# A change to a kernel

A Trainium2 kernel in raw Bass. Each change is traced through the code before it is run; then its result is given, and at the end why.

## The inputs

From the reference program:

~~~python
kernel_name = 'mk_seq_preln_d1_jaxref_r8_66da82'
_drawn_inputs = setup_inputs
def setup_inputs(seed: int=0):
    np.random.seed(seed)
    _w = jnp.asarray
    def _L0_attn_setup():
        import jax, jax.numpy as jnp
        import numpy as np
        key = jax.random.key(seed)
        ks = jax.random.split(key, 6)
        Bsz, S, H, N = (4, 512, 128, 32)
        return {'x': jax.random.normal(ks[0], (Bsz, S, H), jnp.float32), 'A': jax.random.normal(ks[1], (N, N), jnp.float32) * 0.01, 'Bm': jax.random.normal(ks[2], (N, N), jnp.float32) * 0.01, 'C': jax.random.normal(ks[3], (H, N), jnp.float32) * 0.01, 'D': jnp.full((H,), 0.01, jnp.float32), 'W_in': jax.random.normal(ks[4], (N, H), jnp.float32) / np.sqrt(H).astype(np.float32), 'b_in': jnp.zeros((N,), jnp.float32)}
    _L0_attn_in = _L0_attn_setup()
    def _L0_ffn_setup():
        import jax, jax.numpy as jnp
        import numpy as np
        D_MODEL = 128
        NUM_EXPERTS = 8
        HIDDEN = 512
        TOP_K = 2
        key = jax.random.key(seed)
        ks = jax.random.split(key, 6)
        x = jax.random.normal(ks[0], (2, 128, D_MODEL), dtype=jnp.float32)
        gate_w = jax.random.normal(ks[1], (NUM_EXPERTS, D_MODEL), dtype=jnp.float32) * (1.0 / np.sqrt(D_MODEL))
        w1 = jax.random.normal(ks[2], (NUM_EXPERTS, HIDDEN, D_MODEL), dtype=jnp.float32) * (1.0 / np.sqrt(D_MODEL))
        b1 = jax.random.normal(ks[3], (NUM_EXPERTS, HIDDEN), dtype=jnp.float32) * 0.01
        w2 = jax.random.normal(ks[4], (NUM_EXPERTS, D_MODEL, HIDDEN), dtype=jnp.float32) * (1.0 / np.sqrt(HIDDEN))
        b2 = jax.random.normal(ks[5], (NUM_EXPERTS, D_MODEL), dtype=jnp.float32) * 0.01
        return {'x': x, 'gate_w': gate_w, 'w1': w1, 'b1': b1, 'w2': w2, 'b2': b2}
    _L0_ffn_in = _L0_ffn_setup()
    _d = {'L0_attn_x': _L0_attn_in['x'], 'L0_attn_A': _L0_attn_in['A'], 'L0_attn_Bm': _L0_attn_in['Bm'], 'L0_attn_C': _L0_attn_in['C'], 'L0_attn_D': _L0_attn_in['D'], 'L0_attn_W_in': _L0_attn_in['W_in'], 'L0_attn_b_in': _L0_attn_in['b_in'], 'L0_ffn_gate_w': _L0_ffn_in['gate_w'], 'L0_ffn_w1': _L0_ffn_in['w1'], 'L0_ffn_b1': _L0_ffn_in['b1'], 'L0_ffn_w2': _L0_ffn_in['w2'], 'L0_ffn_b2': _L0_ffn_in['b2']}
    _x0 = _d['L0_attn_x']
    _d['L0_attn_x'] = jax.random.normal(jax.random.fold_in(jax.random.key(seed), 1), (16, 256, 128), dtype=_x0.dtype)
    del _x0
    return _d
def setup_inputs(seed=0):
    import zlib
    import numpy as np
    out = dict(_drawn_inputs(seed))
    spreads = {'L0_attn_D': (0.009999999776482582, 0.6), 'L0_attn_b_in': (0.0, 0.8)}
    factors = {'L0_attn_A': 8.0,
     'L0_attn_Bm': 3.528,
     'L0_attn_C': 3.329,
     'L0_attn_W_in': 3.179,
     'L0_ffn_b1': 8.0,
     'L0_ffn_b2': 8.0}
    for name, (base, spread) in spreads.items():
        noise = np.random.default_rng([zlib.crc32(name.encode()), seed]).standard_normal(out[name].shape)
        drawn = base * np.exp(spread * noise) if base else spread * noise
        out[name] = jnp.asarray(drawn.astype(out[name].dtype))
    for name, factor in factors.items():
        out[name] = (out[name] * factor).astype(out[name].dtype)
    return out
~~~

## The kernel

This version passes the check below. Parts that the changes do not touch are left out, as marked.

~~~python
import concourse.bass as bass
from concourse import mybir
from contextlib import ExitStack
FP32 = mybir.dt.float32
ALU = mybir.AluOpType
ACT = mybir.ActivationFunctionType
AX = mybir.AxisListType
P = 128
D = 128
N = 32
J = 4
TILES = 8
COLS = TILES * J
SEQ_CHUNKS = 64
SEQS = 2
GE = 32
G = 4
DOUBLINGS = 6
E = 8
HID = 512
HC = HID // P
EPS = 1e-5
HALVES = 2
HT = TILES // HALVES
SCANBANK = (4, 5)
YBANKS = (6, 7, 4)
GATEBANK = (5, 7)
TOKENS = TILES * J * P
TOP = 2
B = 2 * P
UB = B // P
NB = (TOP * TOKENS + E * (B - 1)) // B
NU = NB * UB
ROW = D + E
WST = HID + HC * D + HC + 1
RING = 6
LOOPED = (NB - 2) // RING * RING
HALF = TOKENS // 2
PACK1, PACK2 = {}, {}
for _pack, _parts in ((PACK1, (("bdA", P), ("bdAT", P), ("Istack", N), ("Bm", N), ("W_in", D), ("b_in", 1), ("quadrant", G))),
                      (PACK2, (("bdC", J * D), ("gateT", GE), ("Dbc", D)))):
    _at = 0
    for _name, _n in _parts:
        _pack[_name] = slice(_at, _at + _n)
        _at += _n
    _pack["all"] = slice(0, _at)
CH = 8
BATCHES = TOP * COLS // CH
ACT_BATCHES = (1, 3, 5)
FP16 = mybir.dt.float16
BF16 = mybir.dt.bfloat16
I32 = mybir.dt.int32
def build(nc, x, pack1, pack2, wall, xg, out):
    ctx = ExitStack()
    with ctx:
        def sb(name, shape, dt=FP32):
            return ctx.enter_context(nc.sbuf_tensor(name, shape, dt))
        def sem(name):
            return ctx.enter_context(nc.semaphore(name))
        bank = [ctx.enter_context(nc.psum_tensor(f"bank{k}", [P, 512], FP32)) for k in range(8)]
        x_sb = sb("x_sb", [P, TILES, J, D])
        p1 = sb("p1", [P, PACK1["all"].stop])
        p2 = sb("p2", [P, PACK2["all"].stop])
        w_sb = sb("w_sb", [P, E, WST])
        Bm_sb, Win_sb, bin_sb = (p1[0:N, PACK1[k]] for k in ("Bm", "W_in", "b_in"))
        Istack, gateT_sb, bdC = p1[:, PACK1["Istack"]], p2[:, PACK2["gateT"]], p2[:, PACK2["bdC"]]
        ident = sb("ident", [P, P])
        eiota = sb("eiota", [P, COLS, E])
        lower = sb("lower", [P, P], BF16)
        ones = sb("ones", [P, P], BF16)
        restart = sb("restart", [P, E, COLS])
        steps = sb("steps", [P, E, TOKENS // B])
        biota = sb("biota", [1, NB, E])
# ... lines 74 to 81 left out
        BA = sb("BA", [N, 2 * J - 1, N])
# ... lines 83 to 93 left out
        xd = sb("xd", [P, TILES, J, D])
        xh = sb("xh", [P, TILES, J, ROW])
        xhT = sb("xhT", [D, TILES, J, P])
        hfull = sb("hfull", [P, TILES, P])
# ... lines 98 to 120 left out
        R = sb("R", [P, BATCHES, P, CH], FP16)
        O1 = sb("O1", [P, 2, NU, CH], FP16)
        O = sb("O", [P, BATCHES, NU, CH], FP16)
        dc = sb("dc", [P, 3, NU])
        idx = sb("idx", [P, NU], I32)
        xr = sb("xr", [P, RING, UB, ROW])
        xgT = sb("xgT", [D, 2, B])
        wst = sb("wst", [P, 2, WST])
# ... lines 129 to 136 left out
        s_id = sem("s_id")
        s_ident = sem("s_ident")
        s_zpad = sem("s_zpad")
        s_pe = sem("s_pe")
        s_set = sem("s_set")
        s_v = sem("s_v")
        s_st = sem("s_st")
        s_var = sem("s_var")
        s_sd = sem("s_sd")
        s_rs = sem("s_rs")
        s_nv = sem("s_nv")
        s_na = sem("s_na")
        s_np = sem("s_np")
        s_T = sem("s_T")
        s_xhT = sem("s_xhT")
        s_H = sem("s_H")
        s_e = [sem(f"s_e{h}") for h in range(HALVES)]
        s_sc = [sem(f"s_sc{h}") for h in range(HALVES)]
        s_carry = sem("s_carry")
        s_Cor = sem("s_Cor")
        s_cor = sem("s_cor")
        s_hf = sem("s_hf")
        s_y = sem("s_y")
        s_xd = sem("s_xd")
        s_x2 = sem("s_x2")
        s_g = sem("s_g")
        s_gT = sem("s_gT")
        s_lg = sem("s_lg")
        s_exp = sem("s_exp")
        s_lgm = sem("s_lgm")
        s_zero = sem("s_zero")
        s_both = sem("s_both")
        s_rank = sem("s_rank")
        s_share = sem("s_share")
        s_sum = sem("s_sum")
        s_total = sem("s_total")
        s_inv = sem("s_inv")
        s_res = sem("s_res")
        s_rows = sem("s_rows")
        s_R = sem("s_R")
        s_O1 = sem("s_O1")
        s_O = sem("s_O")
        s_Oa = sem("s_Oa")
        s_idx = sem("s_idx")
        s_be = sem("s_be")
        s_dec = sem("s_dec")
        s_gat = [sem(f"s_gat{k}") for k in range(RING)]
        s_tx = sem("s_tx")
        s_xgT = sem("s_xgT")
# ... lines 186 to 194 left out
        x_v = x.rearrange("(i q j) d -> q i (j d)", q=P, j=J)
        out_v = out[0:TOKENS, :].rearrange("(i q j) d -> i q (j d)", q=P, j=J)
        xg_v = xg[0:TOKENS, :].rearrange("(i q j) w -> i q j w", q=P, j=J)
        CONSTS = 3 + 10 + 2
        def norm_split(layer, i):
            if layer == 0:
                return (2 if i < HT else 3), J
            return (0, 3) if i < HT else (3, J)
        def normalised(engine, layer, i):
            engine.wait_ge(s_na, TILES * layer + i + 1)
            if norm_split(layer, i)[0]:
                engine.wait_ge(s_nv, (TILES - HT) * layer + i + 1)
            if norm_split(layer, i)[1] < J:
                engine.wait_ge(s_np, i + 1)
        def made_before(engine, t):
            n = sum(a <= t for a in ACT_BATCHES)
            if t in ACT_BATCHES:
                engine.wait_ge(s_Oa, n)
            else:
                engine.wait_ge(s_O, t + 1 - n)
        def scattered(k, turn=0):
            return 16 * UB * (turn * (RING // 2) + k // 2 + 2)
        @block.sync
        def _(sp):
            for h in range(HT):
                sp.dma_start(x_sb[:, 2 * h:2 * h + 2, :, :].rearrange("q i j d -> q i (j d)"),
                             x_v[:, 2 * h:2 * h + 2, :]).then_inc(s_x[h], 16)
            sp.dma_start(w_sb[:, :, :], wall).then_inc(s_w, 16)
            with sp.Fori(0, TILES) as i:
                sp.wait_ge(s_x2, i + 1)
                sp.dma_start(out_v[bass.ds(i, 1)].rearrange("a q n -> q (a n)"),
                             x_sb[:, bass.ds(i, 1), :, :].rearrange("q a j d -> q (a j d)")).then_inc(s_res, 16)
            for i in range(TILES):
                normalised(sp, 1, i)
                sp.dma_start(xg_v[i, :, :, 0:D], xh[:, i, :, 0:D]).then_inc(s_rows, 16)
            sp.wait_ge(s_share, 1)
            for i in range(TILES):
                sp.dma_start(xg_v[i, :, :, D:ROW], xh[:, i, :, D:ROW]).then_inc(s_rows, 16)
        @block.gpsimd
        def _(pool):
            nc.gpsimd.memset(ident[:], 0.0).then_inc(s_id, 1)
            pool.wait_ge(s_id, 1)
            nc.gpsimd.affine_select(out=ident[:], in_=ident[:], compare_op=ALU.not_equal, fill=1.0, base=0,
                                    pattern=[[-1, P]], channel_multiplier=1).then_inc(s_ident, 1)
            pool.wait_ge(s_p2, 16)
            for i in range(TILES):
                pool.wait_ge(s_x[i // 2], 16)
                nc.gpsimd.tensor_tensor(xd[:, i, :, :], x_sb[:, i, :, :],
                                        p2[:, PACK2["Dbc"]].unsqueeze(1).to_broadcast([P, J, D]),
                                        ALU.add).then_inc(s_xd, 1)
            nc.gpsimd.memset(zrow[:], 0.0).then_inc(s_zero, 1)
            pool.wait_ge(s_zero, 1)
            for u in range(UB):
                past = TOKENS + P * u
                nc.gpsimd.dma_start(out[past:past + P, :], zrow[:, 0:D]).then_inc(s_sca[0], 16)
                nc.gpsimd.dma_start(xg[past:past + P, :], zrow[:, :]).then_inc(s_sca[1], 16)
# ... lines 251 to 253 left out
            def count(dst, pattern, base=0, q=0):
                nc.gpsimd.iota(dst, pattern, base=base, channel_multiplier=q,
                               allow_small_or_imprecise_dtypes=True).then_inc(s_const, 1)
            count(eiota[:], [[0, COLS], [-1, E]], base=E)
            count(steps[:], [[0, E], [B, TOKENS // B]])
# ... lines 259 to 268 left out
            nc.gpsimd.affine_select(out=restart[:], in_=restart[:], compare_op=ALU.not_equal, fill=0.0, base=0,
                                    pattern=[[0, E], [1, COLS]], channel_multiplier=0).then_inc(s_const, 1)
            pool.wait_ge(s_rs, HALVES + 1)
            for i in range(HT):
                for j in range(norm_split(1, i)[1], J):
# ... lines 274 to 276 left out
                last.then_inc(s_np, 1)
            pool.wait_ge(s_exp, HALVES)
            made = [0]
            def made_by(ins):
                made[0] += 1
                ins.then_inc(s_sum, 1)
                pool.wait_ge(s_sum, made[0])
            def total(a):
                w = E // 2
                while w:
                    made_by(nc.gpsimd.tensor_tensor(sums[:, :, 0:w], a[:, :, 0:w], a[:, :, w:2 * w], ALU.add))
                    a, w = sums, w // 2
            def over(n):
                pool.wait_ge(s_inv, n + 1)
                return inv[:, n, :].unsqueeze(2).to_broadcast([P, COLS, E])
            total(ex)
            nc.gpsimd.tensor_copy(inv[:, 2, :], sums[:, :, 0]).then_inc(s_total, 1)
            made_by(nc.gpsimd.tensor_tensor(prob[:, :, :], ex[:, :, :], over(0), ALU.mult))
            pool.wait_ge(s_both, HALVES)
            made_by(nc.gpsimd.tensor_tensor(prob[:, :, :], prob[:, :, :], both[:, :, :], ALU.mult))
            total(prob)
# ... lines 298 to 300 left out
            def gather(b):
                if b >= RING:
                    pool.wait_ge(s_ys, b - RING + 1)
                for u in range(UB):
                    nc.gpsimd.indirect_dma_start(
                        out=xr[:, b % RING, u, :], out_offset=None, in_=xg,
                        in_offset=bass.IndirectOffsetOnAxis(ap=idx[:, UB * b + u:UB * b + u + 1], axis=0),
                    ).then_inc(s_gat[b % RING], 16)
            def scatter(b):
                pool.wait_ge(s_ys, b + 1)
                pool.wait_ge(s_sca[(b + 1) % 2], scattered(b - 1))
                for u in range(UB):
                    nc.gpsimd.indirect_dma_start(
                        out=out, in_=ys[:, b % 2, u, :], in_offset=None, compute_op=ALU.add,
                        out_offset=bass.IndirectOffsetOnAxis(ap=idx[:, UB * b + u:UB * b + u + 1], axis=0),
                    ).then_inc(s_sca[b % 2], 16)
            pool.wait_ge(s_dec, 1)
            pool.wait_ge(s_rows, 16 * 2 * TILES)
            pool.wait_ge(s_sca[1], 16 * UB)
            for b in range(RING - 1):
                gather(b)
            pool.wait_ge(s_res, 16 * TILES)
            for b in range(NB):
                if b + RING - 1 < NB:
# ... lines 325 to 329 left out
        def _(act):
            act.dma_start(p1[:, :], pack1).then_inc(s_p1, 16)
            act.dma_start(p2[:, :], pack2).then_inc(s_p2, 16)
            nc.scalar.activation(warm[:, :], nc.const_aps.tensor(1.0, (P, 1), FP32), ACT.Sqrt)
            def copy(dst, src, after):
                act.wait_ge(s_pe, after)
                return nc.scalar.activation(dst, src, ACT.Identity)
            def square(k):
                copy(sq[:, k, :, :], bank[6 + (k + 1) % 2][:, 0:2 * P], 5 + k).then_inc(s_set, 1)
            def root(n):
                c = slice(n % HALVES * HT * J, (n % HALVES + 1) * HT * J)
                act.wait_ge(s_var, n + 1)
                nc.scalar.activation(sd[:, c], var[:, c], ACT.Sqrt).then_inc(s_sd, 1)
            def normalise(layer, i):
                act.wait_ge(s_rs, HALVES * layer + i // HT + 1)
                for j in range(*norm_split(layer, i)):
                    c = J * i + j
                    last = nc.scalar.activation(xh[:, i, j, 0:D], x_sb[:, i, j, :], ACT.Identity,
                                                bias=nmr[:, c:c + 1], scale=rs[:, c:c + 1])
                last.then_inc(s_na, 1)
            def transposed(layer, i):
                act.wait_ge(s_T, TILES * layer + i + 1)
                nc.scalar.activation(xhT[:, i, :, :], bank[i % 2][:, :], ACT.Identity).then_inc(s_xhT, 1)
            def gates(h):
                act.wait_ge(s_g, HT * (h + 1))
                nc.scalar.activation(gT[:, h, :], bank[GATEBANK[h]][:, :], ACT.Identity).then_inc(s_gT, 1)
            copy(pw[:, 2, :, :], bank[7][:, 0:2 * P], 1).then_inc(s_set, 1)
            copy(pw[:, 3:5, :, :], bank[6][:, :], 2).then_inc(s_set, 1)
            root(0)
            act.wait_ge(s_zpad, 1)
            copy(BA[:, J - 1:, :], bank[7][0:N, 0:P], 3).then_inc(s_set, 1)
            normalise(0, 0)
            copy(Gst[:, J - 1:, :], bank[6][:, 0:P], 4).then_inc(s_set, 1)
            normalise(0, 1)
            transposed(0, 0)
            normalise(0, 2)
            transposed(0, 1)
            normalise(0, 3)
            root(1)
            transposed(0, 2)
            transposed(0, 3)
            normalise(0, 4)
            normalise(0, 5)
            copy(hbias[:, :], bank[6][:, P:P + 1], 5).then_inc(s_set, 1)
            square(1)
            for i in range(4, 6):
                transposed(0, i)
                normalise(0, i + 2)
            square(2)
            transposed(0, 6)
            square(3)
            transposed(0, 7)
            square(4)
            square(5)
            for h in range(HALVES):
                act.wait_ge(s_cor, h + 1)
                nc.scalar.activation(hfull[:, h * HT:(h + 1) * HT, :], bank[2 + h][:, :], ACT.Identity,
                                     bias=hbias[:, :]).then_inc(s_hf, 1)
            root(2)
            normalise(1, 0)
            for i in range(1, HT):
                normalise(1, i)
                transposed(1, i - 1)
            root(3)
            transposed(1, HT - 1)
            normalise(1, HT)
            gates(0)
            for i in range(HT + 1, TILES):
                normalise(1, i)
                transposed(1, i - 1)
            transposed(1, TILES - 1)
            gates(1)
            for h in range(HALVES):
                act.wait_ge(s_lgm, h + 1)
                c = slice(h * HT * J, (h + 1) * HT * J)
                nc.scalar.activation(ex[:, c, :], lg[:, c, :], ACT.Exp).then_inc(s_exp, 1)
            def stage(b, k):
                e = nc.scalar.value_load(bexp_i[0:1, bass.ds(b, 1)], min_val=0, max_val=E - 1)
                nc.scalar.activation(wst[:, k % 2, :], w_sb[:, bass.ds(e, 1), :].rearrange("p a n -> p (a n)"),
                                     ACT.Identity).then_inc(s_wst, 1)
            def hidden(b, k):
                for c in range(HC):
                    act.wait_ge(s_up, HC * b + c + 1)
                    nc.scalar.activation(hsb[:, c, :], bank[c][:, 0:B], ACT.Relu,
                                         bias=wst[:, k % 2, WST - 1 - HC + c:WST - HC + c]).then_inc(s_h, 1)
            act.wait_ge(s_const, CONSTS)
            for t in ACT_BATCHES:
                act.wait_ge(s_O1, t + 1)
                for c in range(CH):
                    n = (t * CH + c) % COLS
                    last = nc.scalar.activation(O[:, t, :, c], O1[:, t % 2, :, c], ACT.Copy, scale=number32[:, n:n + 1])
                last.then_inc(s_Oa, 1)
            act.wait_ge(s_w, 16)
            act.wait_ge(s_be, 1)
            stage(0, 0)
            stage(1, 1)
            act.wait_ge(s_wst, 2)
            hidden(0, 0)
            with act.Fori(0, LOOPED // RING) as turn:
                for k in range(RING):
                    b = RING * turn + k
                    hidden(b + 1, k + 1)
                    act.wait_ge(s_yT, b + 1)
                    stage(b + 2, k)
                    act.wait_ge(s_wst, b + 3)
            for b in range(LOOPED, NB):
                if b + 1 < NB:
                    hidden(b + 1, b + 1)
                if b + 2 < NB:
                    act.wait_ge(s_yT, b + 1)
                    stage(b + 2, b)
                    act.wait_ge(s_wst, b + 3)
        @block.vector
        def _(dve):
            chain = [0]
            def link(ins):
                chain[0] += 1
                ins.then_inc(s_v, 1)
                dve.wait_ge(s_v, chain[0])
            def wide(a, n=E):
                return a.unsqueeze(2).to_broadcast([P, a.shape[1], n])
            nc.vector.memset(BA[:, 0:J - 1, :], 0.0)
            nc.vector.memset(Gst[:, 0:J - 1, :], 0.0).then_inc(s_zpad, 1)
            link(nc.vector.memset(ebuf[:], 0.0))
            def statistics(i):
                for j in range(J):
                    last = nc.vector.bn_stats(stats[:, J * i + j, :], x_sb[:, i, j, :])
                last.then_inc(s_st, 1)
            def variance(n):
                c = slice(n % HALVES * HT * J, (n % HALVES + 1) * HT * J)
                even, odd = stats[:, c, 0:3], stats[:, c, 3:6]
                dve.wait_ge(s_st, HT * (n + 1))
                nc.vector.tensor_tensor(mean[:, c], even[:, :, 1], odd[:, :, 1], ALU.add)
                nc.vector.tensor_tensor(tn[:, c], even[:, :, 1], odd[:, :, 1], ALU.subtract)
                link(nc.vector.tensor_tensor(var[:, c], even[:, :, 2], odd[:, :, 2], ALU.add))
                nc.vector.tensor_scalar(mean[:, c], mean[:, c], 0.5, None, ALU.mult)
                link(nc.vector.tensor_tensor(tn[:, c], tn[:, c], tn[:, c], ALU.mult))
                link(nc.vector.tensor_scalar(tn[:, c], tn[:, c], 0.25, EPS, ALU.mult, ALU.add))
                nc.vector.scalar_tensor_tensor(var[:, c], var[:, c], 1.0 / D, tn[:, c],
                                               ALU.mult, ALU.add).then_inc(s_var, 1)
            def inverse(n):
                c = slice(n % HALVES * HT * J, (n % HALVES + 1) * HT * J)
                dve.wait_ge(s_sd, n + 1)
                link(nc.vector.reciprocal(rs[:, c], sd[:, c]))
                link(nc.vector.tensor_tensor(tn[:, c], rs[:, c], rs[:, c], ALU.mult))
                link(nc.vector.tensor_tensor(tn[:, c], tn[:, c], var[:, c], ALU.mult))
                link(nc.vector.tensor_scalar(tn[:, c], tn[:, c], -0.5, 1.5, ALU.mult, ALU.add))
                link(nc.vector.tensor_tensor(rs[:, c], rs[:, c], tn[:, c], ALU.mult))
                nc.vector.scalar_tensor_tensor(nmr[:, c], mean[:, c], -1.0, rs[:, c],
                                               ALU.mult, ALU.mult).then_inc(s_rs, 1)
            def normalise(layer, i):
                for j in range(norm_split(layer, i)[0]):
                    c = J * i + j
                    last = nc.vector.tensor_scalar(xh[:, i, j, 0:D], x_sb[:, i, j, :], mean[:, c:c + 1],
                                                   rs[:, c:c + 1], ALU.subtract, ALU.mult)
                last.then_inc(s_nv, 1)
            for i in range(HT):
                dve.wait_ge(s_x[i // 2], 16)
                statistics(i)
            variance(0)
            dve.wait_ge(s_x[HT // 2], 16)
            statistics(HT)
            inverse(0)
            for i in range(HT):
                normalise(0, i)
            for i in range(HT + 1, TILES):
                dve.wait_ge(s_x[i // 2], 16)
                statistics(i)
            variance(1)
            inverse(1)
            for i in range(HT, TILES):
                normalise(0, i)
            def ends(h):
                dve.wait_ge(s_H, h + 1)
                dve.wait_ge(s_set, 5)
                for g in range(G):
                    last = nc.vector.tensor_scalar(
                        ebuf[N * g:N * g + N, h, :, 1:],
                        bank[2 + h][P - N:P, g * P:g * P + P].rearrange("n (s c) -> n s c", c=SEQ_CHUNKS),
                        hbias[P - N:P, :], None, ALU.add)
                last.then_inc(s_e[h], 1)
            def doubled(h, k):
                step = 1 << k
                dve.wait_ge(s_e[h], k + 1)
                dve.wait_ge(s_sc[h], k + 1)
                nc.vector.tensor_tensor(
                    ebuf[:, h, :, 1 + step:], ebuf[:, h, :, 1 + step:],
                    bank[SCANBANK[h]][:, 0:P].rearrange("n (s c) -> n s c", c=SEQ_CHUNKS)[:, :, 0:SEQ_CHUNKS - step],
                    ALU.add).then_inc(s_e[h], 1)
            ends(0)
            for k in range(3):
                doubled(0, k)
            ends(1)
            dve.wait_ge(s_carry, 1)
            nc.vector.tensor_tensor(
                Cor[:, :, :], bank[SCANBANK[1]][:, 0:P].unsqueeze(1).to_broadcast([P, G, J * N]),
                wide(p1[:, PACK1["quadrant"]], J * N), ALU.mult).then_inc(s_Cor, 1)
            for k in range(3):
                doubled(0, k + 3)
                doubled(1, k)
            def residual(i):
                dve.wait_ge(s_xd, i + 1)
                dve.wait_ge(s_y, i + 1)
                nc.vector.tensor_tensor(x_sb[:, i, :, :], xd[:, i, :, :],
                                        bank[YBANKS[i % len(YBANKS)]][:, :].rearrange("q (j d) -> q j d", j=J),
                                        ALU.add).then_inc(s_x2, 1)
            def after_residual(i):
                dve.wait_ge(s_x2, i + 1)
                statistics(i)
            doubled(1, 3)
            residual(0)
            doubled(1, 4)
            after_residual(0)
            residual(1)
            doubled(1, 5)
            after_residual(1)
            for i in (2, 3):
                residual(i)
                after_residual(i)
            variance(2)
            residual(HT)
            inverse(2)
            after_residual(HT)
            for i in range(HT + 1, TILES):
                residual(i)
                after_residual(i)
            variance(3)
            inverse(3)
            dve.wait_ge(s_rs, 4)
            for i in range(HT, TILES):
                normalise(1, i)
            dve.wait_ge(s_const, CONSTS)
            for h in range(HALVES):
                c = slice(h * HT * J, (h + 1) * HT * J)
                G4 = bank[2 + h][:, :].rearrange("p (j g w) -> p g j w", g=HT, w=GE)[:, :, :, 0:E]
                top4 = r1[:, 0, c].rearrange("p (g j) -> p g j", j=J)
                dve.wait_ge(s_lg, h + 1)
                link(nc.vector.tensor_reduce(top4, G4, AX.X, ALU.max))
                nc.vector.tensor_tensor(lg[:, c, :].rearrange("p (g j) e -> p g j e", j=J), G4,
                                        top4.unsqueeze(3).to_broadcast([P, HT, J, E]), ALU.subtract).then_inc(s_lgm, 1)
                dve.wait_ge(s_lgm, h + 1)
                link(nc.vector.scalar_tensor_tensor(pr[:, c, :], lg[:, c, :], 0.0, eiota[:, c, :],
                                                    ALU.is_equal, ALU.mult))
                link(nc.vector.tensor_reduce(r1[:, 1, c], pr[:, c, :], AX.X, ALU.max))
                link(nc.vector.tensor_tensor(oh[:, 0, c, :], eiota[:, c, :], wide(r1[:, 1, c]), ALU.is_equal))
                link(nc.vector.scalar_tensor_tensor(pr[:, c, :], oh[:, 0, c, :], -3e38, lg[:, c, :],
                                                    ALU.mult, ALU.add))
                link(nc.vector.tensor_reduce(r1[:, 2, c], pr[:, c, :], AX.X, ALU.max))
                link(nc.vector.tensor_tensor(pr[:, c, :], pr[:, c, :], wide(r1[:, 2, c]), ALU.is_equal))
                link(nc.vector.tensor_tensor(pr[:, c, :], pr[:, c, :], eiota[:, c, :], ALU.mult))
                link(nc.vector.tensor_reduce(r1[:, 3, c], pr[:, c, :], AX.X, ALU.max))
                link(nc.vector.tensor_tensor(oh[:, 1, c, :], eiota[:, c, :], wide(r1[:, 3, c]), ALU.is_equal))
                nc.vector.tensor_tensor(both[:, c, :], oh[:, 0, c, :], oh[:, 1, c, :], ALU.add).then_inc(s_both, 1)
            def invert(n):
                dve.wait_ge(s_total, n + 1)
                nc.vector.reciprocal(inv[:, n, :], inv[:, 2 + n, :]).then_inc(s_inv, 1)
            invert(0)
            dve.wait_ge(s_rank, 1)
            link(nc.vector.tensor_copy(tot[:, :, :], bank[1][:, 0:COLS * E].rearrange("p (t e) -> p e t", e=E)))
            link(nc.vector.tensor_tensor_scan(upto[:, :, :].rearrange("p e t -> p (e t)"),
# ... lines 590 to 611 left out
            for t in range(BATCHES):
# ... lines 613 to 621 left out
                if t not in ACT_BATCHES:
                    dve.wait_ge(s_O1, t + 1)
                    m = slice(t * CH % COLS, t * CH % COLS + CH)
                    nc.vector.tensor_tensor(O[:, t, :, :], O1[:, t % 2, :, :],
                                            number[:, m].unsqueeze(1).to_broadcast([P, NU, CH]),
                                            ALU.mult).then_inc(s_O, 1)
            dve.wait_ge(s_idx, 1)
            link(nc.vector.tensor_copy(dc[:, 0, :], bank[4][:, 0:NU]))
            nc.vector.scalar_tensor_tensor(dc[:, 1, :], dc[:, 0, :], 0.0, spare[:, :, :].rearrange("p b u -> p (b u)"),
# ... lines 631 to 633 left out
            nc.vector.scalar_tensor_tensor(idx[:, :], dc[:, 1, :], float(HALF), dc[:, 2, :],
                                           ALU.add, ALU.subtract).then_inc(s_dec, 1)
            link(nc.vector.tensor_tensor(bcmp[:, :, :], biota[:, :, :],
                                         cum[0:1, :].unsqueeze(1).to_broadcast([1, NB, E]), ALU.is_ge))
            link(nc.vector.tensor_reduce(bexp[:, :], bcmp[:, :, :], AX.X, ALU.add))
            nc.vector.tensor_scalar(bexp_i[:, :], bexp[:, :], float(E - 1), None, ALU.min).then_inc(s_be, 1)
            def rows_in(b, k):
                dve.wait_ge(s_tx, b + 1)
                nc.vector.tensor_copy(xgT[:, k % 2, :], bank[6][:, 0:B]).then_inc(s_xgT, 1)
            def rows_out(turn, k):
                b = RING * turn + k
                dve.wait_ge(s_dn, b + 1)
                nc.vector.tensor_scalar(yT[:, :], bank[4][:, 0:B], wst[:, k % 2, WST - 1:WST], None,
                                        ALU.add).then_inc(s_yT, 1)
                e = nc.vector.value_load(bexp_i[0:1, bass.ds(b, 1)], min_val=0, max_val=E - 1)
                dve.wait_ge(s_ot, b + 1)
                dve.wait_ge(s_sca[k % 2], scattered(k - 2, turn))
                for u in range(UB):
                    last = nc.vector.tensor_scalar(ys[:, k % 2, u, :], bank[5][:, u * P:u * P + P],
                                                   xr[:, k, u, bass.ds(e + D, 1)], None, ALU.mult)
                last.then_inc(s_ys, 1)
            dve.wait_ge(s_wst, 2)
            rows_in(0, 0)
            rows_in(1, 1)
# ... lines 658 to 668 left out
        def _(pe):
            mm = nc.tensor.matmul
            def product(dst, lhsT, rhs, start=True, stop=True):
                return mm(dst, lhsT, rhs, start=start, stop=stop)
            bdA, bdAT = p1[:, PACK1["bdA"]], p1[:, PACK1["bdAT"]]
            pe.wait_ge(s_p1, 16)
            product(bank[7][:, 0:P], bdAT, bdA)
            product(bank[7][:, P:2 * P], bdA, bdAT).then_inc(s_pe, 1)
            pe.wait_ge(s_set, 1)
            product(bank[6][:, 0:P], bdAT, pw[:, 2, 0, :])
            product(bank[6][:, P:2 * P], bdA, pw[:, 2, 1, :])
            product(bank[6][:, 2 * P:3 * P], pw[:, 2, 1, :], pw[:, 2, 0, :])
            product(bank[6][:, 3 * P:4 * P], pw[:, 2, 0, :], pw[:, 2, 1, :]).then_inc(s_pe, 1)
            pe.wait_ge(s_set, 2)
            pe.wait_ge(s_ident, 1)
            for k, power in enumerate((ident[0:N, 0:N], p1[0:N, 0:N], pw[0:N, 2, 0, 0:N], pw[0:N, 3, 0, 0:N])):
                last = product(bank[7][0:N, k * N:k * N + N], Bm_sb, power)
            last.then_inc(s_pe, 1)
            pe.wait_ge(s_set, 3)
            product(bank[6][:, 0:P], Win_sb, BA[:, J - 1:, :].rearrange("n k m -> n (k m)")).then_inc(s_pe, 1)
            def bias():
                for i in range(J):
                    last = product(bank[6][:, P:P + 1],
                                   BA[:, J - 1 - i:2 * J - 1 - i, :].rearrange("n k m -> n (k m)"),
                                   bin_sb, start=(i == 0), stop=(i == J - 1))
                last.then_inc(s_pe, 1)
            def carry():
                for j, powerT in enumerate((bdAT, pw[:, 2, 1, :], pw[:, 3, 1, :], pw[:, 4, 1, :])):
                    last = product(bank[SCANBANK[1]][:, j * N:j * N + N], powerT, Istack)
                last.then_inc(s_carry, 1)
            def square(k):
                pe.wait_ge(s_set, 4 + k)
                m, mT = (pw[:, 4, 0, :], pw[:, 4, 1, :]) if k == 1 else (sq[:, k - 1, 0, :], sq[:, k - 1, 1, :])
                product(bank[6 + (k + 1) % 2][:, 0:P], mT, m)
                product(bank[6 + (k + 1) % 2][:, P:2 * P], m, mT).then_inc(s_pe, 1)
            def transposes(layer, i):
                normalised(pe, layer, i)
                for j in range(J):
                    last = nc.tensor.transpose(bank[i % 2][:, j * P:j * P + P], xh[:, i, j, 0:D], ident[:, :])
                last.then_inc(s_T, 1)
            def own(i):
                pe.wait_ge(s_xhT, i + 1)
                for j in range(J):
                    last = mm(bank[2 + i // HT][:, i % HT * P:i % HT * P + P],
                              Gst[:, J - 1 - j:2 * J - 1 - j, :].rearrange("d k n -> d (k n)"), xhT[:, i, j, :],
                              start=(i % HT == 0 and j == 0), stop=(j == J - 1), skip_group_check=True)
                if i % HT == HT - 1:
                    last.then_inc(s_H, 1)
            def double(h, k):
                pe.wait_ge(s_e[h], k + 1)
                if h and not k:
                    pe.wait_ge(s_Cor, 1)
                if k:
                    pe.wait_ge(s_set, 5 + k)
                mm(bank[SCANBANK[h]][:, 0:P].rearrange("n (s c) -> n s c", c=SEQ_CHUNKS),
                   sq[:, k, 0, :] if k else pw[:, 4, 0, :], ebuf[:, h, :, 1:], start=True, stop=True).then_inc(s_sc[h], 1)
            def states(h):
                pe.wait_ge(s_e[h], DOUBLINGS + 1)
                for g in range(G):
                    last = mm(bank[2 + h][:, g * P:g * P + P].rearrange("n (s c) -> n s c", c=SEQ_CHUNKS),
                              Cor[:, g, :], ebuf[:, h, :, 0:SEQ_CHUNKS], start=False, stop=True, skip_group_check=True)
                last.then_inc(s_cor, 1)
            transposes(0, 0)
            transposes(0, 1)
            pe.wait_ge(s_set, 4)
            own(0)
            transposes(0, 2)
            own(1)
            transposes(0, 3)
            own(2)
            bias()
            transposes(0, 4)
            own(3)
            square(1)
            for i in range(5, TILES):
                transposes(0, i)
                own(i - 1)
                square(i - 3)
                if i > 5:
                    double(0, i - 6)
            own(TILES - 1)
            double(0, 2)
            square(5)
            carry()
            def output(i):
                if i >= len(YBANKS):
                    pe.wait_ge(s_x2, i - len(YBANKS) + 1)
                mm(bank[YBANKS[i % len(YBANKS)]][:, :], hfull[:, i, :], bdC, start=True, stop=True).then_inc(s_y, 1)
            def gate(i):
                pe.wait_ge(s_xhT, TILES + i + 1)
                g = i % HT
                mm(bank[GATEBANK[i // HT]][GE * g:GE * g + GE, :], gateT_sb, xhT[:, i, :, :],
                   start=True, stop=True).then_inc(s_g, 1)
            def logits(h):
                pe.wait_ge(s_gT, h + 1)
                for j in range(J):
                    last = nc.tensor.transpose(bank[2 + h][:, j * P:j * P + P], gT[:, h, j * P:j * P + P], ident[:, :])
                last.then_inc(s_lg, 1)
            pe.wait_ge(s_p2, 16)
            double(0, 3)
            double(1, 0)
            double(0, 4)
            double(1, 1)
            double(0, 5)
            double(1, 2)
            states(0)
            double(1, 3)
            pe.wait_ge(s_hf, 1)
            output(0)
            double(1, 4)
            output(1)
            double(1, 5)
            output(2)
            states(1)
            output(3)
            pe.wait_ge(s_hf, 2)
            for i in range(HT, TILES):
                output(i)
            transposes(1, 0)
            transposes(1, 1)
            transposes(1, 2)
            gate(0)
            transposes(1, 3)
            for i in (1, 2, 3):
                gate(i)
            transposes(1, 4)
            transposes(1, 5)
            transposes(1, 6)
            logits(0)
            gate(4)
            transposes(1, 7)
            for i in (5, 6, 7):
                gate(i)
            logits(1)
            pe.wait_ge(s_const, CONSTS)
            pe.wait_ge(s_both, HALVES)
            mm(bank[0][:, 0:COLS * E], lower[:, :], both[:, :, :].rearrange("p t e -> p (t e)"), start=True, stop=True)
            mm(bank[1][:, 0:COLS * E], ones[:, :], both[:, :, :].rearrange("p t e -> p (t e)"),
               start=True, stop=True).then_inc(s_rank, 1)
            for n in range(TOP * COLS):
                if n % CH == 0:
                    pe.wait_ge(s_R, n // CH + 1)
                    made_before(pe, n // CH)
                last = mm(bank[4][:, 0:NU], R[:, n // CH, :, n % CH], O[:, n // CH, :, n % CH], start=(n == 0), stop=(n == TOP * COLS - 1))
            last.then_inc(s_idx, 1)
            def rows_in(turn, k):
                pe.wait_ge(s_gat[k], 16 * UB * (turn + 1))
                for u in range(UB):
                    last = nc.tensor.transpose(bank[6][:, u * P:u * P + P], xr[:, k, u, 0:D], ident[:, :])
                last.then_inc(s_tx, 1)
            def up(b, k):
                pe.wait_ge(s_wst, b + 1)
                pe.wait_ge(s_xgT, b + 1)
                for c in range(HC):
                    mm(bank[c][:, 0:B], wst[:, k % 2, c * P:c * P + P], xgT[:, k % 2, :],
                       start=True, stop=True).then_inc(s_up, 1)
            def down(b, k):
                for c in range(HC):
                    pe.wait_ge(s_h, HC * b + c + 1)
                    last = mm(bank[4][:, 0:B], wst[:, k % 2, HID + c * D:HID + c * D + D], hsb[:, c, :],
                              start=(c == 0), stop=(c == HC - 1))
                last.then_inc(s_dn, 1)
            def rows_out(b):
                pe.wait_ge(s_yT, b + 1)
                for u in range(UB):
                    last = nc.tensor.transpose(bank[5][:, u * P:u * P + P], yT[:, u * P:u * P + P], ident[:, :])
                last.then_inc(s_ot, 1)
            rows_in(0, 0)
            up(0, 0)
            rows_in(0, 1)
            down(0, 0)
            rows_out(0)
            for b in range(RING):
                up(b + 1, b + 1)
                if b > 1:
                    rows_out(b)
                rows_in((b + 2) // RING, (b + 2) % RING)
                down(b + 1, b + 1)
                if b == 0:
                    rows_out(1)
            with pe.Fori(1, LOOPED // RING) as turn:
                for k in range(RING):
                    b = RING * turn + k
                    up(b + 1, k + 1)
                    rows_out(b)
                    rows_in(turn + (k + 2) // RING, (k + 2) % RING)
                    down(b + 1, k + 1)
            for b in range(LOOPED, NB):
                if b + 1 < NB:
                    up(b + 1, b + 1)
                rows_out(b)
                if b + 2 < NB:
                    rows_in((b + 2) // RING, (b + 2) % RING)
                if b + 1 < NB:
                    down(b + 1, b + 1)
def kernel(L0_attn_x, L0_attn_A, L0_attn_Bm, L0_attn_C, L0_attn_D, L0_attn_W_in, L0_attn_b_in,
           L0_ffn_gate_w, L0_ffn_w1, L0_ffn_b1, L0_ffn_w2, L0_ffn_b2):
    import numpy as np
    import concourse.bacc as bacc
    from concourse.bass_utils import run_bass_kernel_spmd
    a = [np.asarray(v) for v in (L0_attn_x, L0_attn_A, L0_attn_Bm, L0_attn_C, L0_attn_D, L0_attn_W_in, L0_attn_b_in,
                                 L0_ffn_gate_w, L0_ffn_w1, L0_ffn_b1, L0_ffn_w2, L0_ffn_b2)]
    x, A, Bm, C, Dv, W_in, b_in, gate_w, w1, b1, w2, b2 = a
    def spread(block, rows, step):
        a = np.zeros((G * rows, G * step), block.dtype)
        for g in range(G):
            a[g * rows:(g + 1) * rows, g * step:g * step + block.shape[1]] = block
        return a
    def top(a):
        return np.concatenate([a, np.zeros((P - N, a.shape[1]), a.dtype)])
    laid = {
        "x": x.reshape(TILES * J * P, D),
        "pack1": np.concatenate([spread(A, N, N), spread(A.T, N, N), np.tile(np.eye(N, dtype=A.dtype), (G, 1)),
                                 top(Bm), top(W_in), top(b_in.reshape(N, 1)),
                                 np.kron(np.eye(G, dtype=A.dtype), np.ones((N, 1), A.dtype))], axis=1),
        "pack2": np.concatenate([spread(C.T, N, D), gate_w.T, np.zeros((D, GE - E), gate_w.dtype), np.tile(Dv, (P, 1))], axis=1),
# ... lines 885 to 890 left out
    args = [nc.dram_tensor(k, v.shape, mybir.dt.float32, kind="ExternalInput").ap() for k, v in laid.items()]
    by = dict(zip(laid, args))
    out = nc.dram_tensor("out", (TOKENS + B, D), mybir.dt.float32, kind="ExternalOutput").ap()
    xg = nc.dram_tensor("xg", (TOKENS + B, ROW), mybir.dt.float32, kind="Internal").ap()
# ... lines 895 to 898 left out
~~~

## The check

Each version is built for the chip and then run in the instruction-level simulator with its race detector on. The run must end, and the outputs must be finite and agree with the reference within bounds. A version can fail by a data race, a semaphore race, a deadlock, NaN or inf, wrong values, a read of memory that it has not written, or a refusal by the build. The simulator fills memory that was never written with NaN and refuses most reads of bytes that still belong to an earlier tile.

## Change 1, to the kernel above

~~~diff
--- before.py
+++ after.py
@@ -23,7 +23,7 @@
 HALVES = 2
 HT = TILES // HALVES
 SCANBANK = (4, 5)
-YBANKS = (6, 7, 4)
+YBANK = (0, 1, 7, 6, 4, 7, 6, 4)
 GATEBANK = (5, 7)
 TOKENS = TILES * J * P
 TOP = 2
@@ -46,7 +46,7 @@
     _pack["all"] = slice(0, _at)
 CH = 8
 BATCHES = TOP * COLS // CH
-ACT_BATCHES = (1, 3, 5)
+ACT_BATCHES = (0, 2, 4, 6)
 FP16 = mybir.dt.float16
 BF16 = mybir.dt.bfloat16
 I32 = mybir.dt.int32
@@ -158,7 +158,8 @@
         s_hf = sem("s_hf")
         s_y = sem("s_y")
         s_xd = sem("s_xd")
-        s_x2 = sem("s_x2")
+        s_x2a = sem("s_x2a")
+        s_x2v = sem("s_x2v")
         s_g = sem("s_g")
         s_gT = sem("s_gT")
         s_lg = sem("s_lg")
@@ -220,10 +221,11 @@
                 sp.dma_start(x_sb[:, 2 * h:2 * h + 2, :, :].rearrange("q i j d -> q i (j d)"),
                              x_v[:, 2 * h:2 * h + 2, :]).then_inc(s_x[h], 16)
             sp.dma_start(w_sb[:, :, :], wall).then_inc(s_w, 16)
-            with sp.Fori(0, TILES) as i:
-                sp.wait_ge(s_x2, i + 1)
-                sp.dma_start(out_v[bass.ds(i, 1)].rearrange("a q n -> q (a n)"),
-                             x_sb[:, bass.ds(i, 1), :, :].rearrange("q a j d -> q (a j d)")).then_inc(s_res, 16)
+            for s_x2 in (s_x2a, s_x2v):
+                for n in range(HT):
+                    i = n + (HT if s_x2 is s_x2v else 0)
+                    sp.wait_ge(s_x2, n + 1)
+                    sp.dma_start(out_v[i], x_sb[:, i, :, :].rearrange("q j d -> q (j d)")).then_inc(s_res, 16)
             for i in range(TILES):
                 normalised(sp, 1, i)
                 sp.dma_start(xg_v[i, :, :, 0:D], xh[:, i, :, 0:D]).then_inc(s_rows, 16)
@@ -381,10 +383,20 @@
             transposed(0, 7)
             square(4)
             square(5)
-            for h in range(HALVES):
+            def states(h):
                 act.wait_ge(s_cor, h + 1)
                 nc.scalar.activation(hfull[:, h * HT:(h + 1) * HT, :], bank[2 + h][:, :], ACT.Identity,
                                      bias=hbias[:, :]).then_inc(s_hf, 1)
+            def residual(i):
+                act.wait_ge(s_y, i + 1)
+                nc.scalar.activation(x_sb[:, i, :, :], bank[YBANK[i]][:, :].rearrange("q (j d) -> q j d", j=J),
+                                     ACT.Identity).then_inc(s_x2a, 1)
+            states(0)
+            residual(0)
+            residual(1)
+            residual(2)
+            states(1)
+            residual(3)
             root(2)
             normalise(1, 0)
             for i in range(1, HT):
@@ -527,25 +539,23 @@
             for k in range(3):
                 doubled(0, k + 3)
                 doubled(1, k)
+            def second(i):
+                dve.wait_ge(s_x2a, i + 1)
+                statistics(i)
             def residual(i):
-                dve.wait_ge(s_xd, i + 1)
                 dve.wait_ge(s_y, i + 1)
                 nc.vector.tensor_tensor(x_sb[:, i, :, :], xd[:, i, :, :],
-                                        bank[YBANKS[i % len(YBANKS)]][:, :].rearrange("q (j d) -> q j d", j=J),
-                                        ALU.add).then_inc(s_x2, 1)
+                                        bank[YBANK[i]][:, :].rearrange("q (j d) -> q j d", j=J),
+                                        ALU.add).then_inc(s_x2v, 1)
             def after_residual(i):
-                dve.wait_ge(s_x2, i + 1)
+                dve.wait_ge(s_x2v, i - HT + 1)
                 statistics(i)
             doubled(1, 3)
-            residual(0)
             doubled(1, 4)
-            after_residual(0)
-            residual(1)
+            second(0)
             doubled(1, 5)
-            after_residual(1)
-            for i in (2, 3):
-                residual(i)
-                after_residual(i)
+            for i in range(1, HT):
+                second(i)
             variance(2)
             residual(HT)
             inverse(2)
@@ -750,10 +760,14 @@
             double(0, 2)
             square(5)
             carry()
+            def sum_(i):
+                pe.wait_ge(s_xd, i + 1)
+                mm(bank[YBANK[i]][:, :], ident[:, :], xd[:, i, :, :], start=True, stop=False)
             def output(i):
-                if i >= len(YBANKS):
-                    pe.wait_ge(s_x2, i - len(YBANKS) + 1)
-                mm(bank[YBANKS[i % len(YBANKS)]][:, :], hfull[:, i, :], bdC, start=True, stop=True).then_inc(s_y, 1)
+                if i > HT:
+                    before = max(n for n in range(i) if YBANK[n] == YBANK[i])
+                    pe.wait_ge(s_x2a if before < HT else s_x2v, before % HT + 1)
+                mm(bank[YBANK[i]][:, :], hfull[:, i, :], bdC, start=(i >= HT), stop=True).then_inc(s_y, 1)
             def gate(i):
                 pe.wait_ge(s_xhT, TILES + i + 1)
                 g = i % HT
@@ -765,21 +779,25 @@
                     last = nc.tensor.transpose(bank[2 + h][:, j * P:j * P + P], gT[:, h, j * P:j * P + P], ident[:, :])
                 last.then_inc(s_lg, 1)
             pe.wait_ge(s_p2, 16)
+            sum_(0)
             double(0, 3)
             double(1, 0)
             double(0, 4)
             double(1, 1)
+            sum_(1)
             double(0, 5)
             double(1, 2)
             states(0)
             double(1, 3)
+            sum_(2)
+            double(1, 4)
             pe.wait_ge(s_hf, 1)
             output(0)
-            double(1, 4)
             output(1)
             double(1, 5)
             output(2)
             states(1)
+            sum_(3)
             output(3)
             pe.wait_ge(s_hf, 2)
             for i in range(HT, TILES):
@@ -837,16 +855,7 @@
             up(0, 0)
             rows_in(0, 1)
             down(0, 0)
-            rows_out(0)
-            for b in range(RING):
-                up(b + 1, b + 1)
-                if b > 1:
-                    rows_out(b)
-                rows_in((b + 2) // RING, (b + 2) % RING)
-                down(b + 1, b + 1)
-                if b == 0:
-                    rows_out(1)
-            with pe.Fori(1, LOOPED // RING) as turn:
+            with pe.Fori(0, LOOPED // RING) as turn:
                 for k in range(RING):
                     b = RING * turn + k
                     up(b + 1, k + 1)
~~~

### Trace

1. Hunks in order.
- `YBANKS` (cycled by `i % 3`) becomes `YBANK = (0, 1, 7, 6, 4, 7, 6, 4)`.
- `ACT_BATCHES` goes from (1, 3, 5) to (0, 2, 4, 6): `O`, `O1`, `s_O`, `s_Oa`.
- `s_x2` splits into `s_x2a` (ACT) and `s_x2v` (DVE).
- SP: the residual stores become a static loop over tiles 0..3 on `s_x2a`, then 4..7 on `s_x2v`.
- ACT: `states(h)` writes `hfull` and `residual(0..3)` write `x_sb`, all from PSUM.
- DVE: `second(i)` for tiles 0..3; `residual` serves only 4..7 and loses `dve.wait_ge(s_xd, i + 1)`.
- PE: `sum_(i)` for 0..3 adds `xd` through `ident`; `output` has new waits and `start=(i >= HT)`.
- PE expert loop: the peeled first turn is removed and Fori starts at 0.

2. Are banks 0, 1, 7, 6 free when `sum_` writes them? Bank 0 last held `transposes(0, 6)` and bank 1 `transposes(0, 7)`. ACT copies them out with `s_xhT` 7 and 8, and `own(TILES - 1)` waits for 8 before `sum_(0)`. Bank 7 last held `square(4)` and bank 6 `square(5)`. ACT's copies raise `s_set` to 9 and 10, and `double(0, 5)` waits `s_set` 5 + 5 = 10 before `sum_(2)` and `sum_(3)`. All four are free.

3. Accumulation of tiles 0..3: `sum_(i)` has start=True over the full 512 columns and 128 partitions, then `output(i)` has start=False on the same bank. Between the two, PE writes only banks 4, 5 and 2, apart from the other `sum_` and `output` banks. The Trainium skill's PSUM page says a matmul without the first flag adds where the bit is set, so the result is xd + y. The sum contracts over partition q with the identity, giving xd[q, (j d)], the layout of the y product. Operands are fp32 in SBUF and one bank out, legal. `ident` is covered by the earlier `pe.wait_ge(s_ident, 1)`, and `xd` by `s_xd` i + 1.

4. Bank reuse by `output`. Tile 4 uses bank 4 and `i > HT` is false, so no new wait. The last reader of bank 4 is `doubled(0, 5)`, which raises `s_e[0]` to 7, and `states(0)` waits for DOUBLINGS + 1 = 7. Tile 5: bank 7, before = 2, waits `s_x2a` 3. Tile 6: bank 6, before = 3, waits `s_x2a` 4. Tile 7: bank 4, before = 4, waits `s_x2v` 1. Each matches the reader.

5. Layer-1 writes onto those banks. `transposes(1, 0)` writes bank 0, which ACT's `residual(0)` read. It waits `s_na` 9, from ACT `normalise(1, 0)`, itself behind `s_rs` 3, behind DVE statistics that waited `s_x2a` up to 4. Bank 1 follows likewise. `gate(4)` writes bank 7, read by DVE `residual(5)`; `transposes(1, 4)` waited `s_nv` 9, a normalise issued after `s_rs` 4, whose chain goes through `s_x2v` 4. Closed.

6. ACT's write of `x_sb[:, i]` for i in 0..3 against older readers. Pool's read for `xd` ended before `s_xd` i + 1, which `sum_(i)` awaited ahead of `s_y`. Layer-0 normalise reads by DVE and ACT ended before `transposes(0, i)`, through `s_nv` and `s_na`. So `act.wait_ge(s_y, i + 1)` carries all of them.

7. Now tiles 4..7 on DVE. The new body is:
`dve.wait_ge(s_y, i + 1)`
`nc.vector.tensor_tensor(x_sb[:, i, :, :], xd[:, i, :, :], bank[YBANK[i]]..., ALU.add).then_inc(s_x2v, 1)`.
Writer of `xd[:, 4]`: Pool's fifth tensor_tensor, announced only by `s_xd` reaching 5. Who waits for 5 or more? `sum_` is called with 0, 1, 2, 3 only, so PE waits at most `s_xd` 4. `output(4)` has no `s_xd` wait, and reads `hfull` and `bdC`. The only DVE wait was the removed one.

8. Could another Pool signal order it indirectly? After the xd loop Pool raises `s_zero`, `s_sca`, `s_const`, `s_np`, `s_sum`, `s_total`, `s_share`. DVE's first wait on `s_const` comes after `residual(7)`, `variance(3)`, `inverse(3)` and the normalises. PE meets `s_np` in `transposes(1, 0)`, issued after `output(7)`. ACT before `s_hf` 2 waits only on `s_pe`, `s_var`, `s_rs`, `s_T`, `s_zpad`, `s_cor`, `s_y`. For DVE `residual(4)` the waits are `s_y` 5, `s_x2a` up to 4, `s_st`, and `s_sd` when `variance`/`inverse` get there. None stems from a Pool instruction later than xd tile 3. The most Pool progress known is `s_xd` 4.

9. Consequence: DVE's read of `xd[:, 4]` is not ordered after Pool's write. DVE's write of `x_sb[:, 4]` is also not ordered after Pool's read of `x_sb[:, 4]`. The same holds for 5, 6 and 7. In time, Pool probably finishes the eight adds early: about 2.6 cycles per element over 512 elements is near 1.1 µs each, well before the scan ends. Values would then be right, but no semaphore orders the pair, which is what the detector looks for. A read of unwritten `xd` would need Pool to be very late.

10. Deadlock among the reordered waits? DVE `second(0)` before `doubled(1, 5)` needs `s_x2a` 1, from ACT `residual(0)`, from `s_y` 1, from `output(0)`. PE issues that after `double(1, 4)`, which needs only `doubled(1, 3)`, and before `double(1, 5)`. ACT `residual(2)` ahead of `states(1)` needs `output(2)`, which stands before PE `states(1)`. No cycle.

11. SP: 8 stores raise `s_res` to 128 = 16 * TILES, as Pool expects. Tiles 0..3 await `s_x2a` 1..4, and 4..7 await `s_x2v` 1..4. Good.

12. Batches: BATCHES = 8. `made_before(0)` awaits `s_Oa` 1; t = 1 awaits `s_O` 2 - 1 = 1; t = 6 awaits `s_Oa` 4; t = 7 awaits `s_O` 8 - 4 = 4. Counts match. The slot guard on `O1` and the writer of `number32` are in omitted lines.

13. PE expert loop at turn 0: `up(1, 1)` writes banks 0..3 after `down(0, 0)` waited `s_h` 4, so `hidden(0)` has read them. `rows_in(0, 2)` overwrites bank 6 after `up(1, 1)` waited `s_xgT` 2. `down(1, 1)` overwrites bank 4 after `rows_out(0)` waited `s_yT` 1. The last trip is unchanged. `up(2)` now precedes `rows_out(1)`, needing DVE's third rows_in before its `s_ot` 2 wait; that DVE loop is left out, though later turns already demand this order.

14. Weighing: the missing `s_xd` wait for tiles 4..7 is certain on every schedule as an unordered pair, and it comes before the routing and expert phases. The new bank plan and accumulation close. The forecast is a reported data race on `xd` (or `x_sb`) between Pool and Vector at `residual(4)`, with values probably right otherwise.

Verdict before the run: it fails with a data race (chance of passing: 5 in 100).

### Result

The version failed with a data race.

~~~text
RaceCondition: Single-core race (core 0)
READ(xd) without proper synchronization with prior op WRITE(xd) which is Pool instruction #12, but this READ is only synchronized with Pool instructions through #11.
Prior Instruction I-123 :  PL TensorTensor wait:S[s_xin2]>=16 out=[dt.float32@xd_set+2048:[[4096, 128], [1, 512]]] in=[dt.float32@x_sb_set+2048:[[4096, 128], [1, 512]], dt.float32@p2_set+544:[[672, 128], [0, 4], [1, 128]]] op=AluOpType.add  update:S[s_xd]++1
Current Instruction I-1458 : DVE TensorTensor wait:S[s_y]>=5 out=[dt.float32@x_sb_set+2048:[[4096, 128], [1, 512]]] in=[dt.float32@xd_set+2048:[[4096, 128], [1, 512]], dt.float32@bank4_set:[[512, 128], [1, 512]]] op=AluOpType.add  update:S[s_x2v]++1
~~~

## Trying a fix

Steps 7 to 9 found this: Pool #12, I-123, writes `xd[:, 4]` (offset 2048, `s_xd` fifth increment), while DVE I-1458, `residual(4)`, waits only `s_y` 5 and is ordered through #11. The repair restores `dve.wait_ge(s_xd, i + 1)`.

~~~diff
--- before.py
+++ after.py
@@ -544,4 +544,5 @@
                 statistics(i)
             def residual(i):
+                dve.wait_ge(s_xd, i + 1)
                 dve.wait_ge(s_y, i + 1)
                 nc.vector.tensor_tensor(x_sb[:, i, :, :], xd[:, i, :, :],
~~~

For tiles 4 to 7 the wait asks for `s_xd` 5 to 8, so Pool's write of `xd` and its read of `x_sb` both precede the DVE add. Pool's eight adds depend on loads alone, so no cycle arises and no space is used. Remaining risk is a later fault hidden by this one, likely in the left-out `O1` slot guards or the DVE expert loop; both appear general. Chance of passing: 85 in 100.

The patched version passed the check.

The run confirms that restoring this wait clears the reported race and that the program ends with accepted values; the patched version was not run on a chip. It cures the fault, giving up only the deletion of that line. "depend on loads alone" is too narrow: Pool's own `pool.wait_ge(s_id, 1)` comes first, though no cycle follows. "both appear general" guesses at left-out lines. No hunk was tested alone.

## Why change 1 failed

The rule, from the Trainium skill's architecture page, is that engines run in parallel and synchronize only through semaphores. In the passing kernel the deleted wait protected the Vector read; the wait that moved to PE in `sum_` covers only the tiles that moved with it.

A chip has the same gap, but harm needs Pool to lag behind the scan. The changed version was not run on a chip, so how often that happens is not shown.

The trace in hindsight. The forecast was right, by the true cause. Steps 7 and 8 decided it, and they hold on that point: step 7 found that no wait asks for more than the counts `sum_` needs, and step 8 ruled out an indirect order. Step 8's list of what Pool raises leaves out `s_gat`, which comes only after `pool.wait_ge(s_dec, 1)`, and so too late to matter. Its list of Vector waits leaves out `s_e`, `s_sc`, `s_carry`, `s_H`, `s_set`, `s_x` and Vector's own `s_v`, but none of these carries later Pool progress. Step 10 is too narrow where it says that `double(1, 4)` needs only `doubled(1, 3)`: it also waits `s_set` 9, with `sum_(2)` before it waiting `s_xd` 3, and `output(0)` waits `s_hf` 1. None of these leads back to `second(0)`, so its finding of no cycle stands.

Step 12 leaves the `O1` slot guard and `number32` to left-out lines, and step 13 does so for the Vector expert loop. The patched version passed with all the remaining changes, so the bank plan, the split accumulation, the batch counts and the turn 0 loop together raise no objection in the simulator. The second pair named in step 9, on `x_sb`, is ordered by the same restored wait.

To carry over. When part of a loop's work moves to another engine and a wait moves with it, list the iterations that stay behind and check that each still waits, directly or through a chain, for a signal of the producer that covers its own tile.
